# A change to a kernel

A Trainium2 kernel in raw Bass. Each change is traced through the code before it is run; then its result is given, and at the end why.

## The inputs

The reference program's inputs, by name, type and shape:

~~~text
x: float32 [64, 768]
src: int32 [2048]
dst: int32 [2048]
edge_attr_256: float32 [2048, 256]
edge_attr_32: float32 [2048, 32]
node_type_6: int32 [64]
L0_gnn_Wn: float32 [768, 768]
L0_gnn_bn: float32 [768]
L0_gnn_We: float32 [768, 256]
L0_gnn_be: float32 [768]
L0_gnn_W1: float32 [3, 768, 1536]
L0_gnn_b1: float32 [3, 768]
L0_gnn_ln_g: float32 [3, 768]
L0_gnn_ln_b: float32 [3, 768]
L0_gnn_W2: float32 [3, 768, 768]
L0_gnn_b2: float32 [3, 768]
L0_gnn_Wqkv: float32 [2304, 768]
L0_gnn_bqkv: float32 [2304]
L0_gnn_Wo: float32 [768, 768]
L0_gnn_bo: float32 [768]
L0_ffn_slots: float32 [64, 768]
L0_ffn_scale: float32 [64]
L0_ffn_fc1_weight: float32 [64, 768, 48]
L0_ffn_fc1_bias: float32 [64, 48]
L0_ffn_fc2_weight: float32 [64, 48, 768]
L0_ffn_fc2_bias: float32 [64, 768]
L0_ffn_norm_weight: float32 [768]
L1_gnn_W_type: float32 [6, 768, 768]
L1_gnn_b_type: float32 [6, 768]
L1_gnn_msg_W1: float32 [1536, 768]
L1_gnn_msg_b1: float32 [768]
L1_gnn_msg_W2: float32 [768, 768]
L1_gnn_msg_b2: float32 [768]
L1_gnn_edge_W1: float32 [32, 192]
L1_gnn_edge_b1: float32 [192]
L1_gnn_edge_W2: float32 [192, 1]
L1_gnn_edge_b2: float32 [1]
L1_gnn_agg_W1: float32 [768, 768]
L1_gnn_agg_b1: float32 [768]
L1_gnn_agg_W2: float32 [768, 768]
L1_gnn_agg_b2: float32 [768]
L1_gnn_out_W: float32 [768, 768]
L1_gnn_out_b: float32 [768]
L1_gnn_ln_g: float32 [768]
L1_gnn_ln_b: float32 [768]
L1_ffn_enc_w: float32 [768, 64]
L1_ffn_enc_b: float32 [64]
L1_ffn_sw_w: float32 [64, 8]
L1_ffn_sw_b: float32 [8]
L1_ffn_w1: float32 [8, 768, 64]
L1_ffn_b1: float32 [8, 64]
L1_ffn_w2: float32 [8, 64, 768]
L1_ffn_b2: float32 [8, 768]
~~~

## The kernel

This version passes the check below. Parts that the changes do not touch are left out, as marked.

~~~python
import concourse.bass as bass
from concourse import mybir
from contextlib import ExitStack
N = 64
E = 2048
D = 768
HALF = D // 2
P = 128
NI = D // P
NJ = NI // 2
L = 3
DE = 256
DA = 32
H4 = D // 4
HEADS = 8
DH = D // HEADS
HJ = HEADS // 2
F = 48
TYPES = 6
R = 64
X = 8
TE = E // P
NB = N * F // D
SB = N // 32
Q = D // 4
SLOT = 3 * D
RING = 14
EPS = 1e-5
# ... lines 29 to 32 left out
C_G, C_B, C_ENCB, C_SCALE = 0, L * NI, 2 * L * NI, 2 * L * NI + 1
COL_PACK = 2 * L * NI + 2
def chunk(i):
    return 3 * (i % 2) + i // 2
def load_order():
    order = [("ef", 0), ("ef", 1), ("We", 0), ("Wn", 0), ("Wn", 1)]
    for l in range(L):
        order += [(f"W1a{l}", 0), (f"W1a{l}", 1), (f"W1b{l}", 0), (f"W1b{l}", 1), (f"W2{l}", 0), (f"W2{l}", 1)]
    order += [(f"W{c}", k) for c in "qkvo" for k in range(2)]
    order += [(f"fc1{b}", k) for b in range(NB) for k in range(2)]
    order += [(f"fc2{b}", k) for b in range(NB) for k in range(2)]
    order += [(f"Wt{t}", k) for t in range(TYPES) for k in range(2)]
    order += [("Wm", k) for k in range(4)]
    order += [(w, k) for w in ("Wm2", "Wg1", "Wg2", "Wout", "w1", "w2") for k in range(2)]
    return order
def part_width(name):
    return {"ef": TE // 2 * DE, "We": 2 * D, "w1": 3 * X * R, "w2": 2 * D}.get(name, SLOT)
BY_CHUNK = [("Wt5", 1), ("Wm", 2), ("Wm", 3)]
LOADS = load_order()
LOAD = {part: k for k, part in enumerate(LOADS)}
COMBINES = ["x0", "slots", "l0", "l1", "l2", "f0", "tok", "g1", "go", "f1"]
POWERS = ["x0", "slots", "l0", "l1", "l2", "f0", "tok", "g1", "go", "f1"]
TURNS = ["x0", "edges", "slots", "l0", "l1", "l2", "nodes", "attn", "tok", "xn1", "h", "x3"]
CHAIN = ["Wm2", "Wg1", "Wg2", "Wout"]
LEFT = 2 * P
GATES = [2, 4, 6, 8]
CONSTS = ["ident", "iota", "mix", "blocks", "small", "pair", "fills", "slotmask", "probs"]
def build(nc, ins, out):
    fp32, bf16, i32, f32r = mybir.dt.float32, mybir.dt.bfloat16, mybir.dt.int32, mybir.dt.float32r
    ALU, ACT, AX = mybir.AluOpType, mybir.ActivationFunctionType, mybir.AxisListType
    ctx = ExitStack()
    with ctx:
        def sb(name, shape, dt=fp32):
            return ctx.enter_context(nc.sbuf_tensor(name, shape, dt))
        def bank(name):
            return ctx.enter_context(nc.psum_tensor(name, [P, 512], fp32))
        def sem(name):
            return ctx.enter_context(nc.semaphore(name))
        ring = sb("ring", [P, RING, SLOT])
        bias = sb("bias", [P, D])
        rows4 = sb("rows4", [P, 4, HALF])
        tail = sb("tail", [P, X + 1])
# ... lines 75 to 79 left out
        row = sb("row", [P, HALF])
        keep = sb("keep", [P, HALF])
        hrow = sb("hrow", [P, HALF])
        tmp = sb("tmp", [P, HALF])
        cols = sb("cols", [P, NI, N])
        hbias = x0
        slots = sb("slots", [P, HALF])
        x3 = slots
        slots_t = sb("slots_t", [P, NI, N])
        edges2 = sb("edges2", [P, NJ, 4, N])
        comb = sb("comb", [P, NJ, 4, N])
        cols2 = comb[:, :, :, :].rearrange("p j q n -> p (j q) n")[:, 0:NI]
        spread = sb("spread", [P, 4, N])
        idx = sb("idx", [P, 2 * TE], i32)
        idxf = sb("idxf", [P, 2 * TE])
        types = sb("types", [P, N], i32)
        typesf = sb("typesf", [P, N])
        typemask = sb("typemask", [P, TYPES, N])
        typesel = sb("typesel", [P, N])
        irow_i = sb("irow_i", [P, N], i32)
        irow = sb("irow", [P, N])
        icol_i = sb("icol_i", [P, 1], i32)
        icol = sb("icol", [P, 1])
        ramp_i = sb("ramp_i", [P, X], i32)
        ramp = sb("ramp", [P, X])
        pair = sb("pair", [P, E], f32r)
        pq = sb("pq", [P, 2, D], f32r)
        ident_b = sb("ident_b", [P, P], bf16)
        to_dst = sb("to_dst", [P, TE, N])
        ones_b = sb("ones_b", [P, 1], bf16)
        degsel = sb("degsel", [P, N])
        gatesel = sb("gatesel", [P, N])
        routesel = sb("routesel", [P, N])
        ident = sb("ident", [P, P])
        swap2 = sb("swap2", [P, P])
        sum2 = sb("sum2", [P, P])
        pairup = sb("pairup", [P, N])
        nhalf = sb("nhalf", [P, 1])
        slotmask = sb("slotmask", [P, NJ, P], bf16)
        scratch = sb("scratch", [P, 1])
        stat6 = sb("stat6", [P, 12])
        mv = sb("mv", [P, len(COMBINES), 2])
        pin = sb("pin", [P, len(POWERS)])
        pout = sb("pout", [P, len(POWERS)])
        small = sb("small", [P, 8])
        ea = sb("ea", [P, 4, P])
        ew1 = sb("ew1", [P, 4 * H4])
        gate_in = sb("gate_in", [P, TE])
        gate_z = sb("gate_z", [P, TE])
        gate_e = sb("gate_e", [P, TE])
        gate_d = sb("gate_d", [P, TE])
        gate = sb("gate", [P, TE])
        encw = sb("encw", [P, NI, R])
        sww = sb("sww", [R, X])
        big = sb("big", [P, 2048 + 4 * HALF])
        ends_b = big[:, 0:1024].bitcast(bf16).rearrange("p (t a n) -> p t a n", t=TE, a=2)
        both_b = big[:, 1024:2048].bitcast(bf16).rearrange("p (t a n) -> p t a n", t=TE, a=2)
        ehid = big[:, 2048:2048 + 4 * H4].rearrange("p (k c) -> p k c", k=2)
        eprod = big[:, 2048 + 4 * H4:2048 + 8 * H4].rearrange("p (k c) -> p k c", k=2)
        qt = big[0:DH, 0:HJ * P].rearrange("p (j n) -> p j n", j=HJ)
        kt = big[0:DH, HJ * P:2 * HJ * P].rearrange("p (j n) -> p j n", j=HJ)
        qrow = big[:, 1024:1024 + HALF]
        krow = big[:, 1408:1408 + HALF]
        vrow = big[:, 1792:1792 + HALF]
        shifted = big[:, 2176:2432].rearrange("p (j m) -> p j m", j=HJ)
        probs = big[:, 2432:2944].rearrange("p (j m) -> p j m", j=HJ)
        probs_t = big[:, 2944:3456].rearrange("p (j m) -> p j m", j=HJ)
        hid = big[:, 0:SB * HALF].rearrange("p (b c) -> p b c", b=SB)
        hid_t = big[:, SB * HALF:2 * SB * HALF].rearrange("p (b j n) -> p b j n", b=SB, j=NJ)
        mixed = big[:, 2 * SB * HALF:2 * SB * HALF + SB * Q].rearrange("p (b c) -> p b c", b=SB)
        typed = big[:, 0:TYPES * HALF].rearrange("p (t i n) -> p t i n", t=TYPES, i=NI)
        msg = big[:, 0:3 * D].rearrange("p (k c) -> p k c", k=3)
        combine_w = edges2[:, :, :, :].rearrange("p j q n -> p (j q n)")[:, 0:2 * SB * P].rearrange("p (q k n) -> p q k n", q=2, k=SB)
        dispatch_w = sb("dispatch_w", [P, P])
        soft = sb("soft", [P, N])
        soft2 = sb("soft2", [P, 1 + SB, P])
        mx = sb("mx", [P, HJ])
        ssum = sb("ssum", [P, HJ])
        rsum = sb("rsum", [P, HJ])
        enc_t = sb("enc_t", [R, 2, N])
        lg = sb("lg", [P, X])
        pe_ = sb("pe_", [P, X])
        cand = sb("cand", [P, X])
        route4 = sb("route4", [P, X // 2])
        route_pad = sb("route_pad", [N, P])
        T = [bank(f"T{k}") for k in range(3)]
        ACC = [bank(f"ACC{k}") for k in range(4)]
        SM = bank("SM")
        chain_acc = [(ACC[1], ACC[3]), (ACC[2], T[2])]
        arrived = [sem(f"arrived{k}") for k in range(RING)]
        ring_used = sem("ring_used")
        x_in, idx_in, type_in, bias_in, col_in, tail_in = (sem(n) for n in ("x_in", "idx_in", "type_in", "bias_in", "col_in", "tail_in"))
        ew1_clear = sem("ew1_clear")
        rows_made, rows_kept = sem("rows_made"), sem("rows_kept")
        slots_in, ea_in, ew1_in, encw_in, sww_in = (sem(n) for n in ("slots_in", "ea_in", "ew1_in", "encw_in", "sww_in"))
        chunk_in = {part: [sem(f"chunk_in_{part[0]}_{part[1]}_{i}") for i in range(3)] for part in BY_CHUNK}
        out_done = sem("out_done")
        consts_made, pool_link = sem("consts_made"), sem("pool_link")
        dve_link = sem("dve_link")
        stats_ready, combined, power_asked, power_done = sem("stats_ready"), sem("combined"), sem("power_asked"), sem("power_done")
        rows_ready, turned_a, turned_b, cols_a, cols_b = sem("rows_ready"), sem("turned_a"), sem("turned_b"), sem("cols_a"), sem("cols_b")
        onehots, onehot_copy, sums_made, spread_ready = sem("onehots"), sem("onehot_copy"), sem("sums_made"), sem("spread_ready")
        edges_made, edges_kept = sem("edges_made"), sem("edges_kept")
        nodes_ready, comb_made, comb_ready = sem("nodes_ready"), sem("comb_made"), sem("comb_ready")
        gate_made, gate_relu, gate_mult, gate_red = sem("gate_made"), sem("gate_relu"), sem("gate_mult"), sem("gate_red")
        gate_asked, gate_exp, gate_ready, gsum_made, gsum_ready = sem("gate_asked"), sem("gate_exp"), sem("gate_ready"), sem("gsum_made"), sem("gsum_ready")
        q_row, k_row, v_row, heads_turned, q_cols, k_cols = (sem(n) for n in ("q_row", "k_row", "v_row", "heads_turned", "q_cols", "k_cols"))
        scores_made, scores_shift, probs_made, probs_turned = sem("scores_made"), sem("scores_shift"), sem("probs_made"), sem("probs_turned")
        probs_a, probs_b, attn_made = sem("probs_a"), sem("probs_b"), sem("attn_made")
        logits_made, logits_max, soft_made, soft_ready, soft_turned = sem("logits_made"), sem("logits_max"), sem("soft_made"), sem("soft_ready"), sem("soft_turned")
        weights_act, weights_dve, mixed_made, mixed_a, mixed_b = sem("weights_act"), sem("weights_dve"), sem("mixed_made"), sem("mixed_a"), sem("mixed_b")
        hid_made, hid_turned, hid_masked, y_ready, mix_out = sem("hid_made"), sem("hid_turned"), sem("hid_masked"), sem("y_ready"), sem("mix_out")
        typed_ready, typesel_ready = sem("typed_ready"), sem("typesel_ready")
        pair_turned, pq_left, pq_round, pq_rest = (sem(n) for n in ("pair_turned", "pq_left", "pq_round", "pq_rest"))
        tail_bias = sem("tail_bias")
        left_made, left_ready, left_turned, left_cols = (sem(n) for n in ("left_made", "left_ready", "left_turned", "left_cols"))
        right_ready, right_turned, right_cols = (sem(n) for n in ("right_ready", "right_turned", "right_cols"))
        pair_ready, gathered_left, gathered_right, msg_act, msg_dve, scattered = sem("pair_ready"), sem("gathered_left"), sem("gathered_right"), sem("msg_act"), sem("msg_dve"), sem("scattered")
        enc_made, enc_ready, route_made, route_max, route_exp = sem("enc_made"), sem("enc_ready"), sem("route_made"), sem("route_max"), sem("route_exp")
        route_ready, route_turned, routesel_ready = sem("route_ready"), sem("route_turned"), sem("routesel_ready")
        w1_made, exp_ready, left_used = sem("w1_made"), sem("exp_ready"), sem("left_used")
        gelu_made, exp_turned, exp_cols, final_ready = sem("gelu_made"), sem("exp_turned"), sem("exp_cols"), sem("final_ready")
        def used(name, part=1):
            return LOAD[name, part] + 1
        def slot(name, part):
            k = LOAD[name, part]
            return ring[:, k % RING, 0:part_width(name)]
        def at(names, name):
            return names.index(name) + 1
        def halves(ap, n=HALF):
            return [(h, ap[h * N:(h + 1) * N, 0:n]) for h in range(2)]
        block = ctx.enter_context(nc.Block())
        @block.sync
        def _(sp):
            sp.dma_start(x0[:, :], ins["x"]).then_inc(x_in, 16)
            for k, (name, part) in enumerate(LOADS):
# ... lines 216 to 219 left out
                if (name, part) in BY_CHUNK:
                    for i in range(3):
                        cs = slice(i * D, (i + 1) * D)
                        sp.dma_start(slot(name, part)[:, cs], src[:, part * w:(part + 1) * w][:, cs])\
                            .then_inc(chunk_in[name, part][i], 16)
                    if (name, part) == ("Wm", 3):
                        sp.dma_start(encw[:, :, :], ins["encw"].rearrange("p (i r) -> p i r", i=NI)).then_inc(encw_in, 16)
                        sp.dma_start(sww[:, :], ins["sww"]).then_inc(sww_in, 16)
                    continue
                sp.dma_start(slot(name, part), src[:, part * w:(part + 1) * w]).then_inc(arrived[k % RING], 16)
                if (name, part) == ("Wn", 0):
                    sp.wait_ge(ew1_clear, 1)
                    for t in range(4):
                        sp.dma_start(ew1[t * DA:(t + 1) * DA, t * H4:(t + 1) * H4], ins["ew1"]).then_inc(ew1_in, 16)
                    sp.dma_start(ea[:, :, :], ins["ea"].rearrange("p (g e) -> p g e", g=4)).then_inc(ea_in, 16)
            sp.wait_ge(final_ready, 1)
            sp.dma_start(out, row[:, :]).then_inc(out_done, 16)
            sp.wait_ge(out_done, 16)
        @block.gpsimd
        def _(pool):
            links = [0]
            def link(op):
                links[0] += 1
                op.then_inc(pool_link, 1)
                pool.wait_ge(pool_link, links[0])
            made = [0]
            def done(op):
                made[0] += 1
                op.then_inc(consts_made, 1)
                pool.wait_ge(consts_made, made[0])
            def diagonal(ap, base, pattern, fill):
                return nc.gpsimd.affine_select(out=ap, in_=ap, pattern=pattern, compare_op=ALU.not_equal, fill=fill,
                                               base=base, channel_multiplier=1)
            link(nc.gpsimd.memset(ident[:, :], 0.0))
            done(diagonal(ident[:, :], 0, [[-1, P]], 1.0))
            done(nc.gpsimd.iota(irow_i[:, :], pattern=[[1, N]], base=0, channel_multiplier=0))
            link(nc.gpsimd.memset(swap2[:, :], 0.0))
            link(nc.gpsimd.memset(sum2[:, :], 0.0))
            link(nc.gpsimd.memset(nhalf[:, :], -0.5))
            link(diagonal(swap2[0:N, N:P], 0, [[-1, N]], 1.0))
            done(diagonal(swap2[N:P, 0:N], 0, [[-1, N]], 1.0))
            def power(name):
                k = POWERS.index(name)
                pool.wait_ge(power_asked, k + 1)
                nc.gpsimd.tensor_tensor(pout[:, k:k + 1], pin[:, k:k + 1], nhalf[:, :], ALU.pow).then_inc(power_done, 1)
            power("x0")
            link(nc.gpsimd.memset(spread[:, :, :], 0.0))
            link(diagonal(spread[0:N, 0, :], 0, [[-1, N]], 1.0))
            done(diagonal(spread[N:P, 2, :], 0, [[-1, N]], 1.0))
            for h in range(2):
                link(diagonal(sum2[h * N:(h + 1) * N, :].rearrange("p (a n) -> p a n", a=2), 0, [[0, 2], [-1, N]], 1.0))
            link(nc.gpsimd.iota(icol_i[:, :], pattern=[[0, 1]], base=-ROW_TYPE, channel_multiplier=1))
            link(nc.gpsimd.iota(ramp_i[:, :], pattern=[[-1, X]], base=X, channel_multiplier=0))
            link(nc.gpsimd.memset(ones_b[:, :], 1.0))
            link(nc.gpsimd.memset(degsel[:, :], 0.0))
            done(nc.gpsimd.memset(gatesel[:, :], 0.0))
            link(nc.gpsimd.memset(pairup[:, :], 0.0))
            link(diagonal(pairup[0:N, :], 0, [[-1, N]], 1.0))
            done(diagonal(pairup[N:P, :], 0, [[-1, N]], 1.0))
            done(nc.gpsimd.memset(edges2[:, :, :, :], 0.0))
            power("slots")
            link(nc.gpsimd.memset(dispatch_w[:, :], 0.0))
            link(nc.gpsimd.memset(route_pad[:, :], 0.0))
            link(nc.gpsimd.memset(slotmask[:, :, :], 1.0))
            mask4 = slotmask[:, :, :].rearrange("p j (g s) -> p j g s", g=4)
            link(nc.gpsimd.affine_select(out=mask4, in_=mask4, pattern=[[P, NJ], [HALF, 4], [-F, 32]],
                                         compare_op=ALU.is_ge, fill=0.0, base=0, channel_multiplier=1))
            done(nc.gpsimd.affine_select(out=mask4, in_=mask4, pattern=[[-P, NJ], [-HALF, 4], [F, 32]],
                                         compare_op=ALU.is_ge, fill=0.0, base=F - 1, channel_multiplier=-1))
            def gate_products(first, last):
                for u in range(first, last):
                    pool.wait_ge(gate_relu, u + 1)
                    if u >= 2:
                        pool.wait_ge(gate_red, u - 1)
                    nc.gpsimd.tensor_tensor(eprod[:, u % 2, :], ehid[:, u % 2, :], rows4[:, 3, :], ALU.mult).then_inc(gate_mult, 1)
            pool.wait_ge(rows_kept, 1)
            gate_products(0, GATES[0])
            for l in range(L):
                power(f"l{l}")
                gate_products(GATES[l], GATES[l + 1])
            pool.wait_ge(gate_red, TE // 2)
            link(nc.gpsimd.memset(combine_w, 0.0))
            done(nc.gpsimd.memset(probs, 0.0))
            for name in POWERS[POWERS.index("f0"):]:
                power(name)
        @block.tensor
        def _(pe):
            def mm(o, lhsT, rhs, start=True, stop=True):
                return nc.tensor.matmul(o, lhsT, rhs, start=start, stop=stop)
            def ready(name, part):
                k = LOAD[name, part]
                whole = [LOADS[m] not in BY_CHUNK for m in range(k % RING, k + 1, RING)]
                pe.wait_ge(arrived[k % RING], 16 * sum(whole))
            def combine(name, pieces=1):
                pe.wait_ge(stats_ready, COMBINES.index(name) + 1)
                mm(SM[:, 0:6 * pieces], ident[:, :], stat6[:, 0:6 * pieces])
                mm(SM[:, 6 * pieces:12 * pieces], swap2[:, :], stat6[:, 0:6 * pieces]).then_inc(combined, 1)
            def combine_sums(name):
                k = COMBINES.index(name)
                pe.wait_ge(stats_ready, k + 1)
                mm(SM[:, 0:1], sum2[:, :], mv[:, k, 0:1]).then_inc(combined, 1)
            def turn(name, src):
                pe.wait_ge(rows_ready, at(TURNS, name))
                for j in range(NJ):
                    o = T[j // 2][:, (j % 2) * P:(j % 2 + 1) * P]
                    last = nc.tensor.transpose(o, src[:, j * P:(j + 1) * P], ident[:, :])
                    if j == 1:
                        last.then_inc(turned_a, 1)
                last.then_inc(turned_b, 1)
            def pick(k, n=N):
                return ident[:, k:k + 1].to_broadcast([P, n])
            def add_bias(acc, k, stat=None, width=HALF, end=False):
                for h in range(2):
                    last = mm(acc[h * N:(h + 1) * N, 0:width], pick(k) if stat is None else stat,
                              bias[:, h * width:(h + 1) * width], True, end)
                return last
            def product(acc, stationary, name, turn_name=None, first=False, end=True, width=HALF, per=3, n=NI):
                for i in range(n):
                    if turn_name and i == 0:
                        pe.wait_ge(cols_a, at(TURNS, turn_name))
                    if turn_name and i == 4:
                        pe.wait_ge(cols_b, at(TURNS, turn_name))
                    if (name, i // per) in BY_CHUNK:
                        pe.wait_ge(chunk_in[name, i // per][i % per], 16)
                    elif i % per == 0:
                        ready(name, i // per)
                    w = slot(name, i // per).rearrange("p (i c) -> p i c", i=per)
                    for h in range(2):
                        last = mm(acc[h * N:(h + 1) * N, 0:width], stationary(i),
                                  w[:, i % per, h * width:(h + 1) * width], first and i == 0, end and i == n - 1)
                    if i % per == per - 1:
                        last.then_inc(ring_used, 1)
            def chunks(t):
                return lambda i: t[:, i, :]
            def edge_sums(part):
                ready("ef", part)
                ef = slot("ef", part).rearrange("p (t c) -> p t c", c=DE)
                for t in range(TE // 2):
                    tt = part * TE // 2 + t
                    h = t % 2
                    last = mm(ACC[1][h * N:(h + 1) * N, 0:DE], to_dst[:, tt, :], ef[:, t, :], tt < 2, tt >= TE - 2)
                last.then_inc(ring_used, 1)
# ... lines 362 to 367 left out
            for t in range(TE):
                mm(ACC[3][:, 0:N], both_b[:, t, :, :], ends_b[:, t, 1, :], t == 0, t == TE - 1)
            pe.wait_ge(consts_made, at(CONSTS, "small"))
            for t in range(TE):
                last = mm(ACC[3][0:1, N:2 * N], ones_b[:, :], ends_b[:, t, 1, :], t == 0, t == TE - 1)
# ... lines 373 to 394 left out
            combine_sums("slots")
            mm(ACC[3][:, 0:2 * H4], pick(ROW_EDGE2, P), bias[:, 0:2 * H4]).then_inc(rows_made, 1)
            pe.wait_ge(cols_a, at(TURNS, "edges"))
            pe.wait_ge(cols_b, at(TURNS, "edges"))
# ... lines 399 to 408 left out
            def gate_hidden(first, last):
                for u in range(first, last):
                    acc = ACC[2 + u % 2]
                    if u >= 2:
                        pe.wait_ge(gate_relu, u - 1)
                    mm(acc[:, 0:2 * H4], pick(ROW_EDGE1, P), bias[:, 0:2 * H4], True, False)
                    mm(acc[:, 0:2 * H4], ea[:, u // 2, :], ew1[:, (u % 2) * 2 * H4:(u % 2 + 1) * 2 * H4], False, True)\
                        .then_inc(gate_made, 1)
# ... lines 417 to 444 left out
            for k, (src, there) in enumerate(((qrow, q_row), (krow, k_row))):
                pe.wait_ge(there, 1)
                for j in range(HJ):
                    last = nc.tensor.transpose(T[k][0:DH, j * P:(j + 1) * P], src[:, j * DH:(j + 1) * DH], ident[:, :])
                last.then_inc(heads_turned, 1)
            pe.wait_ge(q_cols, 1)
# ... lines 451 to 457 left out
            for k in range(2):
                for j in range(2):
                    last = nc.tensor.transpose(T[k][:, j * P:(j + 1) * P], probs[:, 2 * k + j, :], ident[:, :])
                last.then_inc(probs_turned, 1)
            pe.wait_ge(v_row, 1)
# ... lines 463 to 485 left out
            for t in range(TE):
                last = mm(SM[ROW_MSG2:ROW_MSG2 + 1, 0:N], gate[:, t:t + 1], to_dst[:, t, :], t == 0, t == TE - 1)
            last.then_inc(gsum_made, 1)
            pe.wait_ge(soft_ready, 1)
            for k in range(1 + SB):
                last = nc.tensor.transpose(T[0][:, k * P:(k + 1) * P], soft2[:, k, :], ident[:, :])
            last.then_inc(soft_turned, 1)
            pe.wait_ge(weights_act, 1)
# ... lines 494 to 497 left out
            def fc1(b):
                for g in range(4):
                    mm(ACC[b][32 * g:32 * g + 32, 0:Q], pick(ROW_FC1 + b, 32), bias[:, g * Q:(g + 1) * Q], True, False)
                if b == 0:
                    pe.wait_ge(mixed_a, 1)
# ... lines 503 to 512 left out
            def turn_hidden(k):
                pe.wait_ge(hid_made, 2 * k + 2)
                for j in range(NJ):
                    last = nc.tensor.transpose(T[1 + k][:, j * P:(j + 1) * P], hid[:, k, j * P:(j + 1) * P], ident[:, :])
                last.then_inc(hid_turned, 1)
            fc1(0)
# ... lines 519 to 523 left out
            for k in range(SB):
                pe.wait_ge(hid_made, 2 * k + 2)
                for c in range(4):
                    mm(ACC[k][32 * c:32 * c + 32, 0:Q], ident[:, ROW_FC2 + 32 * k:ROW_FC2 + 32 * k + 32],
                       bias[:, c * Q:(c + 1) * Q], True, False)
                pe.wait_ge(hid_masked, k + 1)
                for g in range(4):
# ... lines 531 to 551 left out
            for f in range(2):
                mm(ACC[1 + f][N:P, 0:HALF], pick(ROW_MSG1), bias[:, f * HALF:(f + 1) * HALF], True, False)
            turn("xn1", keep)
            for t in range(TYPES):
# ... lines 556 to 560 left out
            def pq_product(k):
# ... lines 562 to 573 left out
                last.then_inc(ring_used, 1)
            banks = [(T[0], T[1]), (T[2], SM), (ACC[3], ACC[1])]
            def gather(t, f):
                if t >= 3:
                    pe.wait_ge((msg_act, msg_dve)[f], t - 2)
                for k in range(2):
                    if t == 0 and f == 1:
                        pe.wait_ge((pq_round, pq_rest)[k], 1)
                    last = mm(banks[t % 3][f][:, 0:HALF], pair[:, t * P:(t + 1) * P],
                              pq[:, k, f * HALF:(f + 1) * HALF], k == 0, k == 1)
                last.then_inc((gathered_left, gathered_right)[f], 1)
            def scatter(t):
                pe.wait_ge(msg_act, t + 1)
                pe.wait_ge(msg_dve, t + 1)
                for h in range(2):
                    last = mm(ACC[0][h * N:(h + 1) * N, 0:HALF], to_dst[:, t, :], msg[:, t % 3, h * HALF:(h + 1) * HALF],
                              t == 0, t == TE - 1)
                last.then_inc(scattered, 1)
# ... lines 592 to 601 left out
            def turn_left(src):
                n = turns[0]
                pe.wait_ge(left_ready, n + 1)
                for j in range(2):
                    last = nc.tensor.transpose(T[0][:, j * P:(j + 1) * P], src[:, j * P:(j + 1) * P], ident[:, :])
                last.then_inc(left_turned, 1)
            def turn_right(src):
                n = turns[0]
                pe.wait_ge(right_ready, n + 1)
                nc.tensor.transpose(T[1][:, 0:P], src[:, LEFT:HALF], ident[:, :]).then_inc(right_turned, 1)
                turns[0] += 1
            turns = [0]
            pe.wait_ge(gsum_ready, 1)
            def chain_bias(n, stat):
                for side, (lo, hi) in enumerate(((0, LEFT), (LEFT, HALF))):
                    for h in range(2):
                        mm(chain_acc[n % 2][side][h * N:(h + 1) * N, 0:hi - lo], stat,
                           bias[:, h * HALF + lo:h * HALF + hi], True, False)
            chain_bias(0, gatesel[:, :])
            turn_left(row)
# ... lines 622 to 645 left out
            for side in range(2):
                if side == 1:
                    pe.wait_ge(left_used, 1)
                for h in range(2):
                    c0 = h * 4 * R + side * 2 * R
                    mm(ACC[2 * side][h * N:(h + 1) * N, 0:2 * R], pick(ROW_FFN1), bias[:, c0:c0 + 2 * R], True, False)
            def keep_warm(n):
                for _ in range(n):
                    mm(T[0][:, 0:P], ident[:, :], ident[:, :])
# ... lines 655 to 665 left out
            def exp_turn(j):
                pe.wait_ge(exp_ready, j + 1)
                nc.tensor.transpose(T[j][:, 0:P], tmp[:, j * P:(j + 1) * P], ident[:, :]).then_inc(exp_turned, 1)
            for side in range(2):
                for i in range(NI):
# ... lines 671 to 676 left out
                    if side == 1 and i == 4:
                        pe.wait_ge(route_ready, 1)
                        nc.tensor.transpose(ACC[3][:, 0:N], route_pad[:, :], ident[0:N, 0:N]).then_inc(route_turned, 1)
                        exp_turn(0)
                    w = slot("w1", i // 3).rearrange("p (i c) -> p i c", i=3)
# ... lines 682 to 689 left out
            def exp_product(side, j):
                acc, lo, hi = ((ACC[1], 0, LEFT), (T[2], LEFT, HALF))[side]
                w = slot("w2", j).rearrange("p (i c) -> p i c", i=2)
                for i in range(2):
                    for h in range(2):
                        last = mm(acc[h * N:(h + 1) * N, 0:hi - lo], cols2[:, 2 * j + i, :],
                                  w[:, i, h * HALF + lo:h * HALF + hi], j == 0 and i == 0, False)
                return last
            def exp_bias(side):
                acc, lo, hi = ((ACC[1], 0, LEFT), (T[2], LEFT, HALF))[side]
                for h in range(2):
                    last = mm(acc[h * N:(h + 1) * N, 0:hi - lo], routesel[:, :], bias[:, h * HALF + lo:h * HALF + hi], False, True)
                return last
# ... lines 703 to 715 left out
        def _(dve):
            v = nc.vector
            links = [0]
            def link(op):
                links[0] += 1
                op.then_inc(dve_link, 1)
                dve.wait_ge(dve_link, links[0])
            def statistics(name, src, piece=0):
                k = COMBINES.index(name)
                v.bn_stats(stat6[:, 6 * piece:6 * piece + 6], src).then_inc(stats_ready, 1)
                dve.wait_ge(combined, k + 1)
                return v.bn_aggr(mv[:, k, :], SM[:, 0:12 * (piece + 1)])
            def moments(name, src, piece=0):
                link(statistics(name, src, piece))
                k, q = COMBINES.index(name), POWERS.index(name)
                v.tensor_scalar(pin[:, q:q + 1], mv[:, k, 1:2], EPS, None, ALU.add).then_inc(power_asked, 1)
            def root(name):
                q = POWERS.index(name)
                dve.wait_ge(power_done, q + 1)
                return pout[:, q:q + 1]
            def normalise(dst, name, src):
                r = root(name)
                k = COMBINES.index(name)
                return v.tensor_scalar(dst, src, mv[:, k, 0:1], r, ALU.subtract, ALU.mult)
            def collect(name, dst=None):
                dve.wait_ge(turned_a, at(TURNS, name))
                v.tensor_copy(cols[:, 0:4, :] if dst is None else dst, T[0][:, 0:4 * N]).then_inc(cols_a, 1)
            def sums_root(name, src, squares, least):
                k, q = COMBINES.index(name), POWERS.index(name)
                v.tensor_tensor_reduce(out=squares, in0=src, in1=src, scale=1.0, scalar=0.0, op0=ALU.mult,
                                            op1=ALU.add, accum_out=mv[:, k, 0:1]).then_inc(stats_ready, 1)
                dve.wait_ge(combined, k + 1)
                v.tensor_scalar(pin[:, q:q + 1], SM[:, 0:1], least, None, ALU.max).then_inc(power_asked, 1)
            v.memset(ew1[:, :], 0.0).then_inc(ew1_clear, 1)
            dve.wait_ge(idx_in, 16)
# ... lines 751 to 753 left out
            def onehot(o, c0):
                return v.tensor_tensor(o, idxf[:, c0:c0 + TE].unsqueeze(2).to_broadcast([P, TE, N]),
                                       irow[:, :].unsqueeze(1).to_broadcast([P, TE, N]), ALU.is_equal)
# ... lines 757 to 765 left out
            collect("x0")
            v.tensor_copy(ident_b[:, :], ident[:, :]).then_inc(onehots, 1)
            dve.wait_ge(consts_made, at(CONSTS, "blocks"))
            dve.wait_ge(sums_made, 1)
# ... lines 770 to 790 left out
            for l in range(L):
# ... lines 792 to 819 left out
                if l < L - 1:
                    last.then_inc(nodes_ready, 1)
                else:
                    last.then_inc(rows_ready, 1)
            while u < TE // 2:
# ... lines 825 to 859 left out
            v.tensor_scalar(pin[:, kf:kf + 1], mv[:, cf, 1:2], 1.0 + EPS, EPS * EPS, ALU.mult, ALU.add).then_inc(power_asked, 1)
            v.tensor_scalar(small[:, 1:2], mv[:, cf, 1:2], (1.0 + EPS) * EPS ** 2, EPS ** 4, ALU.mult, ALU.add)
            dve.wait_ge(rows_kept, 2)
            link(v.scalar_tensor_tensor(out=tmp[:, :], in0=x1[:, :], scalar=mv[:, cf, 0:1], in1=rows4[:, 0, :],
                                        op0=ALU.subtract, op1=ALU.mult))
            sums_root("tok", tmp[:, :], hrow[:, :], small[:, 1:2])
            v.tensor_scalar(keep[:, :], tmp[:, :], root("f0"), None, ALU.mult)
            v.tensor_scalar(row[:, :], tmp[:, :], root("tok"), None, ALU.mult).then_inc(rows_ready, 1)
            collect("tok")
            dve.wait_ge(logits_made, 1)
            v.tensor_reduce(small[:, 1:2], ACC[0][:, 0:N], AX.X, ALU.max, negate=True).then_inc(logits_max, 1)
            dve.wait_ge(soft_made, 1)
            link(v.reciprocal(small[:, 3:4], small[:, 2:3]))
            v.tensor_scalar(soft2[:, 0, :].rearrange("p (a n) -> p a n", a=2),
                            soft[:, :].unsqueeze(1).to_broadcast([P, 2, N]), small[:, 3:4], None, ALU.mult)
            for k in range(SB):
                last = v.tensor_scalar(soft2[:, 1 + k, :].rearrange("p (a n) -> p a n", a=4),
                                       soft[:, 32 * k:32 * k + 32].unsqueeze(1).to_broadcast([P, 4, 32]),
                                       small[:, 3:4], None, ALU.mult)
            last.then_inc(soft_ready, 1)
            dve.wait_ge(soft_turned, 1)
            v.tensor_copy(dispatch_w[N:P, N:P], T[0][N:P, N:P]).then_inc(weights_dve, 1)
            dve.wait_ge(gsum_made, 1)
            v.tensor_copy(gatesel[ROW_MSG2:ROW_MSG2 + 1, :], SM[ROW_MSG2:ROW_MSG2 + 1, 0:N]).then_inc(gsum_ready, 1)
            dve.wait_ge(mixed_made, 1)
            v.tensor_copy(cols[:, 0:4, :], T[1][:, 0:4 * N].rearrange("p (i n) -> p i n", n=N)).then_inc(mixed_a, 1)
# ... lines 886 to 914 left out
            v.tensor_tensor(pq[:, 1, HALF:D], ACC[2][:, 0:HALF], pq[:, 0, HALF:D].bitcast(fp32), ALU.subtract)\
                .then_inc(pq_rest, 1)
            second = [T[1], SM, ACC[1]]
            for t in range(TE):
                dve.wait_ge(gathered_right, t + 1)
# ... lines 920 to 923 left out
            def left_out(n):
                dve.wait_ge(left_turned, n + 1)
                v.tensor_copy((cols, cols2)[n % 2][:, 0:4, :], T[0][:, 0:LEFT]).then_inc(left_cols, 1)
# ... lines 927 to 929 left out
            for n, name in enumerate(CHAIN[:-1]):
                for side, cs in enumerate((slice(0, LEFT), slice(LEFT, HALF))):
                    if side == 0:
                        dve.wait_ge(left_made, n + 1)
                        dve.wait_ge(right_turned, n + 1)
                    else:
                        dve.wait_ge(ring_used, used(name))
                    acc = chain_acc[n % 2][side][:, 0:cs.stop - cs.start]
                    if name == "Wm2":
                        op = v.tensor_copy(row[:, cs], acc)
                    elif name == "Wg1":
                        op = v.tensor_scalar(row[:, cs], acc, 0.0, None, ALU.max)
                    else:
                        op = v.tensor_tensor(row[:, cs], acc, hbias[:, cs], ALU.add)
                    op.then_inc(left_ready if side == 0 else right_ready, 1)
                    if side == 0:
                        left_out(n + 1)
# ... lines 947 to 949 left out
            dve.wait_ge(left_used, 1)
            v.bn_stats(stat6[:, 0:6], tmp[:, 0:LEFT])
            dve.wait_ge(ring_used, used("Wout"))
            link(v.tensor_tensor(tmp[:, LEFT:HALF], acc[1][:, 0:HALF - LEFT], keep[:, LEFT:HALF], ALU.add))
# ... lines 954 to 965 left out
            dve.wait_ge(route_made, 1)
            link(v.tensor_tensor(lg[:, :], T[2][:, 0:X], tail[:, 0:X], ALU.add))
            link(v.tensor_reduce(small[:, 7:8], lg[:, :], AX.X, ALU.max))
            link(v.scalar_tensor_tensor(out=cand[:, :], in0=lg[:, :], scalar=small[:, 7:8], in1=ramp[:, :],
                                        op0=ALU.is_equal, op1=ALU.mult))
            link(v.tensor_reduce(mx[:, 0:1], cand[:, :], AX.X, ALU.max))
            for h in range(2):
                rows = slice(h * N, (h + 1) * N)
                v.tensor_scalar(route4[rows, :], cand[rows, 4 * h:4 * h + 4], mx[rows, 0:1], None, ALU.is_equal)
            v.tensor_scalar(route_pad[:, ROW_FFN2:ROW_FFN2 + X], cand[0:N, :], mx[0:N, 0:1], None, ALU.is_equal)\
                .then_inc(route_ready, 1)
            dve.wait_ge(route_ready, 1)
            for j in range(2):
                dve.wait_ge(gelu_made, j + 1)
                cs = slice(2 * j * R, 2 * (j + 1) * R)
                v.tensor_tensor(tmp[:, cs].rearrange("p (e r) -> p e r", e=2), hrow[:, cs].rearrange("p (e r) -> p e r", e=2),
                                route4[:, 2 * j:2 * j + 2].unsqueeze(2).to_broadcast([P, 2, R]), ALU.mult).then_inc(exp_ready, 1)
# ... lines 983 to 985 left out
            v.tensor_copy(routesel[:, :], ACC[3][:, 0:N]).then_inc(routesel_ready, 1)
            v.tensor_scalar(small[:, 4:5], small[:, 7:8], -1.0, None, ALU.mult).then_inc(route_max, 1)
            dve.wait_ge(route_exp, 1)
            link(v.reciprocal(small[:, 6:7], small[:, 5:6]))
            dve.wait_ge(left_made, len(CHAIN) + 1)
            v.scalar_tensor_tensor(out=row[:, 0:LEFT], in0=ACC[1][:, 0:LEFT], scalar=small[:, 6:7], in1=x3[:, 0:LEFT],
                                   op0=ALU.mult, op1=ALU.add)
            dve.wait_ge(ring_used, used("w2"))
            v.scalar_tensor_tensor(out=row[:, LEFT:HALF], in0=T[2][:, 0:HALF - LEFT], scalar=small[:, 6:7], in1=x3[:, LEFT:HALF],
                                   op0=ALU.mult, op1=ALU.add).then_inc(final_ready, 1)
        @block.scalar
        def _(act):
            a = nc.scalar
            def copy(dst, src):
                return a.activation(dst, src, ACT.Copy)
            def collect(name, dst=None):
                act.wait_ge(turned_b, at(TURNS, name))
                copy(cols[:, 4:6, :] if dst is None else dst,
                     T[1][:, 0:2 * N].rearrange("p (i n) -> p i n", n=N)).then_inc(cols_b, 1)
            act.dma_start(idx[:, :], ins["idx"]).then_inc(idx_in, 16)
            act.dma_start(bias[:, :], ins["bias"]).then_inc(bias_in, 16)
            act.dma_start(slots[:, :], ins["slots"]).then_inc(slots_in, 16)
            act.dma_start(colp[:, :], ins["colp"]).then_inc(col_in, 16)
# ... lines 1009 to 1025 left out
            def gate_hidden(first, last):
                for u in range(first, last):
                    act.wait_ge(gate_made, u + 1)
                    if u >= 2:
                        act.wait_ge(gate_mult, u - 1)
                    a.activation(ehid[:, u % 2, :], ACC[2 + u % 2][:, 0:2 * H4], ACT.Relu).then_inc(gate_relu, 1)
            gate_hidden(0, GATES[0])
            for l in range(L):
                gate_hidden(GATES[l], GATES[l] + 1)
                act.wait_ge(turned_a, at(TURNS, f"l{l}"))
                for i in range(4):
                    op = a.activation(cols[:, i, :], T[0][:, i * N:(i + 1) * N], ACT.Relu,
                                      scale=colp[:, C_G + l * NI + i:C_G + l * NI + i + 1],
                                      bias=colp[:, C_B + l * NI + i:C_B + l * NI + i + 1])
                op.then_inc(cols_a, 1)
                gate_hidden(GATES[l] + 1, GATES[l + 1])
            collect("nodes")
            act.wait_ge(gate_asked, 1)
            a.activation(gate_e[:, :], gate_z[:, :], ACT.Exp, scale=-1.0).then_inc(gate_exp, 1)
            act.wait_ge(ring_used, used("Wq"))
            copy(qrow, ACC[0][:, 0:HALF]).then_inc(q_row, 1)
# ... lines 1047 to 1052 left out
            for h in range(2):
                rows = slice(h * N, (h + 1) * N)
                a.activation(probs[rows, :, h * N:(h + 1) * N], shifted[rows, :, :], ACT.Exp, scale=DH ** -0.5)\
                    .then_inc(probs_made, 1)
            act.wait_ge(probs_turned, 2)
# ... lines 1058 to 1063 left out
            act.wait_ge(logits_max, 1)
            a.activation(soft[:, :], ACC[0][:, 0:N], ACT.Exp, bias=small[:, 1:2], accum_out=small[:, 2:3]).then_inc(soft_made, 1)
            act.wait_ge(soft_turned, 1)
            copy(dispatch_w[0:N, 0:N], T[0][0:N, N:P]).then_inc(weights_act, 1)
            act.wait_ge(mixed_made, 1)
            copy(cols[:, 4:6, :], T[2][:, 0:2 * N].rearrange("p (i n) -> p i n", n=N)).then_inc(mixed_b, 1)
            for c in range(4):
                rows = slice(32 * c, 32 * c + 32)
                copy(combine_w[rows, c % 2, :, c // 2 * N:(c // 2 + 1) * N],
                     T[0][rows, P:(1 + SB) * P].rearrange("p (k n) -> p k n", k=SB)[:, :, 0:N]).then_inc(weights_act, 1)
            for b in range(NB):
                act.wait_ge(ring_used, used(f"fc1{b}"))
                a.activation(hid[:, b // 2, b % 2 * Q:(b % 2 + 1) * Q], ACC[b][:, 0:Q], ACT.Gelu).then_inc(hid_made, 1)
            for k in range(SB):
                act.wait_ge(ring_used, used(f"fc2{2 * k + 1}"))
                copy(mixed[:, k, :], ACC[k][:, 0:Q]).then_inc(y_ready, 1)
            collect("xn1")
            collect("h")
            act.wait_ge(ring_used, used("Wm", 3))
            copy(pq[:, 0, HALF:D], ACC[2][:, 0:HALF]).then_inc(pq_round, 1)
            first = [T[0], T[2], ACC[3]]
            act.wait_ge(gate_ready, 1)
            for t in range(TE):
                act.wait_ge(gathered_left, t + 1)
                if t >= 3:
                    act.wait_ge(scattered, t - 2)
                a.activation(msg[:, t % 3, 0:HALF], first[t % 3][:, 0:HALF], ACT.Relu, scale=gate[:, t:t + 1]).then_inc(msg_act, 1)
            act.wait_ge(scattered, TE)
            act.wait_ge(left_ready, 1)
            copy(row[:, LEFT:HALF], ACC[0][:, LEFT:HALF]).then_inc(right_ready, 1)
            for n in range(len(CHAIN)):
                act.wait_ge(right_turned, n + 1)
                copy((cols, cols2)[n % 2][:, 4:6, :], T[1][:, 0:2 * N].rearrange("p (i n) -> p i n", n=N)).then_inc(right_cols, 1)
            collect("x3")
            for j in range(2):
                if j == 0:
                    act.wait_ge(w1_made, 1)
                else:
                    act.wait_ge(ring_used, used("w1"))
                a.activation(hrow[:, 2 * j * R:2 * (j + 1) * R], ACC[2 * j][:, 0:2 * R], ACT.Gelu).then_inc(gelu_made, 1)
            act.wait_ge(route_max, 1)
            a.activation(pe_[:, :], lg[:, :], ACT.Exp, bias=small[:, 4:5], accum_out=small[:, 5:6]).then_inc(route_exp, 1)
def _weight(w, groups=1):
    import numpy as np
    rows, cols = w.shape
    n = rows // P
    half = n // 2
    order = [half * (i % 2) + i // 2 for i in range(n)]
    return np.ascontiguousarray(w.reshape(n, P, cols)[order].transpose(1, 0, 2)).reshape(P, n * cols)
def _halves(x):
    import numpy as np
    return np.ascontiguousarray(x.reshape(N, 2, HALF).transpose(1, 0, 2)).reshape(P, HALF)
def kernel(**inputs):
    import numpy as np
    import concourse.bacc as bacc
    from concourse.bass_utils import run_bass_kernel_spmd
    g = {k: np.asarray(v) for k, v in inputs.items()}
    a = {"x": _halves(g["x"]), "slots": _halves(g["L0_ffn_slots"])}
    a["idx"] = np.concatenate([g["src"].reshape(P, TE), g["dst"].reshape(P, TE)], axis=1)
    a["types"] = g["node_type_6"].reshape(1, N)
    a["ef"] = g["edge_attr_256"].reshape(P, TE * DE)
    a["ea"] = np.ascontiguousarray(g["edge_attr_32"].reshape(P, 4, 4, DA).transpose(2, 3, 1, 0)).reshape(P, 4 * P)
    a["ew1"] = g["L1_gnn_edge_W1"]
    a["We"] = np.ascontiguousarray(g["L0_gnn_We"].T.reshape(2, P, D).transpose(1, 0, 2)).reshape(P, 2 * D)
    a["Wn"] = _weight(g["L0_gnn_Wn"].T)
    for l in range(L):
        w = g["L0_gnn_W1"][l].T
        a[f"W1a{l}"], a[f"W1b{l}"], a[f"W2{l}"] = _weight(w[:D]), _weight(w[D:]), _weight(g["L0_gnn_W2"][l].T)
    for k, c in enumerate("qkv"):
        a[f"W{c}"] = _weight(g["L0_gnn_Wqkv"][k * D:(k + 1) * D].T)
    a["Wo"] = _weight(g["L0_gnn_Wo"].T)
    fc1 = g["L0_ffn_fc1_weight"].reshape(SB, 4, 2, 4, D, F).transpose(0, 2, 4, 1, 3, 5).reshape(NB, D, D)
    fc2 = g["L0_ffn_fc2_weight"].reshape(NB, NI, P, D).transpose(0, 2, 1, 3).reshape(NB, P, NI * D)
    for b in range(NB):
        a[f"fc1{b}"] = _weight(fc1[b])
# ... lines 1139 to 1141 left out
    both = [_weight(w).reshape(P, NI, 2, HALF) for w in (g["L1_gnn_msg_W1"][:D], g["L1_gnn_msg_W1"][D:])]
# ... lines 1143 to 1148 left out
    a["sww"] = g["L1_ffn_sw_w"]
    bias = np.zeros((P, D), np.float32)
    bias[ROW_BE], bias[ROW_BN], bias[ROW_BO] = g["L0_gnn_be"], g["L0_gnn_bn"], g["L0_gnn_bo"]
    bias[ROW_B1:ROW_B1 + L], bias[ROW_B2:ROW_B2 + L] = g["L0_gnn_b1"], g["L0_gnn_b2"]
    bias[ROW_BQKV:ROW_BQKV + 3] = g["L0_gnn_bqkv"].reshape(3, D)
    bias[ROW_FC1:ROW_FC1 + NB] = g["L0_ffn_fc1_bias"].reshape(SB, 4, 2, 4, F).transpose(0, 2, 1, 3, 4).reshape(NB, D)
    bias[ROW_TYPE:ROW_TYPE + TYPES] = g["L1_gnn_b_type"]
    bias[ROW_MSG1], bias[ROW_MSG2] = g["L1_gnn_msg_b1"], g["L1_gnn_msg_b2"]
    bias[ROW_AGG1], bias[ROW_AGG2], bias[ROW_OUT] = g["L1_gnn_agg_b1"], g["L1_gnn_agg_b2"], g["L1_gnn_out_b"]
    bias[ROW_FFN1, 0:X * R] = g["L1_ffn_b1"].reshape(X * R)
    bias[ROW_EDGE1, 0:H4] = g["L1_gnn_edge_b1"]
    bias[ROW_EDGE1, H4:2 * H4] = g["L1_gnn_edge_b1"]
    bias[ROW_NORM], bias[ROW_LNG], bias[ROW_LNB] = g["L0_ffn_norm_weight"], g["L1_gnn_ln_g"], g["L1_gnn_ln_b"]
    bias[ROW_EDGE2, 0:2 * H4] = np.concatenate([g["L1_gnn_edge_W2"].reshape(H4)] * 2)
    bias[ROW_FFN2:ROW_FFN2 + X] = g["L1_ffn_b2"]
    bias[ROW_FC2:ROW_FC2 + N] = g["L0_ffn_fc2_bias"]
    a["bias"] = bias
    a["tail"] = np.concatenate([g["L1_ffn_sw_b"], g["L1_gnn_edge_b2"]]).reshape(1, X + 1)
    colp = np.zeros((P, COL_PACK), np.float32)
# ... lines 1168 to 1178 left out
    for name, v in a.items():
        v = np.ascontiguousarray(v)
        arrays[f"in_{name}"] = v
        ins[name] = nc.dram_tensor(f"in_{name}", v.shape, mybir.dt.from_np(v.dtype), kind="ExternalInput").ap()
    out = nc.dram_tensor("out", (P, HALF), mybir.dt.float32, kind="ExternalOutput").ap()
# ... lines 1184 to 1188 left out
~~~

## The check

Each version is built for the chip and then run in the instruction-level simulator with its race detector on. The run must end, and the outputs must be finite and agree with the reference within bounds. A version can fail by a data race, a semaphore race, a deadlock, NaN or inf, wrong values, a read of memory that it has not written, or a refusal by the build. The simulator fills memory that was never written with NaN and refuses most reads of bytes that still belong to an earlier tile.

## Change 1, to the kernel above

~~~diff
--- before.py
+++ after.py
@@ -111,7 +111,6 @@
         gatesel = sb("gatesel", [P, N])
         routesel = sb("routesel", [P, N])
         ident = sb("ident", [P, P])
-        swap2 = sb("swap2", [P, P])
         sum2 = sb("sum2", [P, P])
         pairup = sb("pairup", [P, N])
         nhalf = sb("nhalf", [P, 1])
@@ -253,11 +252,11 @@
             link(nc.gpsimd.memset(ident[:, :], 0.0))
             done(diagonal(ident[:, :], 0, [[-1, P]], 1.0))
             done(nc.gpsimd.iota(irow_i[:, :], pattern=[[1, N]], base=0, channel_multiplier=0))
-            link(nc.gpsimd.memset(swap2[:, :], 0.0))
             link(nc.gpsimd.memset(sum2[:, :], 0.0))
             link(nc.gpsimd.memset(nhalf[:, :], -0.5))
-            link(diagonal(swap2[0:N, N:P], 0, [[-1, N]], 1.0))
-            done(diagonal(swap2[N:P, 0:N], 0, [[-1, N]], 1.0))
+            for h in range(2):
+                last = diagonal(sum2[h * N:(h + 1) * N, :].rearrange("p (a n) -> p a n", a=2), 0, [[0, 2], [-1, N]], 1.0)
+                (done if h else link)(last)
             def power(name):
                 k = POWERS.index(name)
                 pool.wait_ge(power_asked, k + 1)
@@ -266,8 +265,6 @@
             link(nc.gpsimd.memset(spread[:, :, :], 0.0))
             link(diagonal(spread[0:N, 0, :], 0, [[-1, N]], 1.0))
             done(diagonal(spread[N:P, 2, :], 0, [[-1, N]], 1.0))
-            for h in range(2):
-                link(diagonal(sum2[h * N:(h + 1) * N, :].rearrange("p (a n) -> p a n", a=2), 0, [[0, 2], [-1, N]], 1.0))
             link(nc.gpsimd.iota(icol_i[:, :], pattern=[[0, 1]], base=-ROW_TYPE, channel_multiplier=1))
             link(nc.gpsimd.iota(ramp_i[:, :], pattern=[[-1, X]], base=X, channel_multiplier=0))
             link(nc.gpsimd.memset(ones_b[:, :], 1.0))
@@ -312,8 +309,10 @@
                 pe.wait_ge(arrived[k % RING], 16 * sum(whole))
             def combine(name, pieces=1):
                 pe.wait_ge(stats_ready, COMBINES.index(name) + 1)
-                mm(SM[:, 0:6 * pieces], ident[:, :], stat6[:, 0:6 * pieces])
-                mm(SM[:, 6 * pieces:12 * pieces], swap2[:, :], stat6[:, 0:6 * pieces]).then_inc(combined, 1)
+                for h in range(2):
+                    rows = slice(h * N, (h + 1) * N)
+                    last = mm(SM[:, 6 * pieces * h:6 * pieces * (h + 1)], sum2[rows, :], stat6[rows, 0:6 * pieces])
+                last.then_inc(combined, 1)
             def combine_sums(name):
                 k = COMBINES.index(name)
                 pe.wait_ge(stats_ready, k + 1)
~~~

### Trace

1. The diff in order.
 - Hunk 1 drops the SBUF tensor `swap2` [128,128].
 - Hunk 2 (Pool) drops the memset and two diagonals of `swap2`. It builds the two diagonals of `sum2` there instead, h=0 with `link`, h=1 with `done`. It touches `pool_link`, `consts_made`.
 - Hunk 3 (Pool) drops the later `sum2` loop, two links after the `spread` block.
 - Hunk 4 (TensorE) changes `combine`. Two matmuls with K=128 (`ident`, `swap2`) become two with K=64, over `sum2[rows, :]` and `stat6[rows, ...]`. Both write bank SM, with one `combined` increment on the last.

2. Do the `consts_made` positions still match `CONSTS`? In the new order `ident` gives 1, `irow_i` gives 2, the h=1 diagonal of `sum2` gives 3 ("mix"), and `spread[N:P, 2, :]` gives 4 ("blocks"). `gatesel` gives 5, `pairup` 6, `edges2` 7, `slotmask` 8 and `probs` 9. The old third increment was the second `swap2` diagonal. Each `done` also waits on its own count, so every value keeps one meaning.

3. Is `sum2` complete at count 3? `link(nc.gpsimd.memset(sum2[:, :], 0.0))` waits for completion, then comes the `nhalf` link. For h=0, `(done if h else link)(last)` takes `link` and waits; for h=1 it takes `done`. The helper `link` uses `links[0]` for both increment and wait, so removing two links and moving two does not disturb the numbering. The memset is therefore finished before either diagonal reads it. The Trainium skill's GPSIMD reference asks for such a semaphore wait when another core's bytes are read, and each step here has one.

4. What does `sum2` hold? The pattern `[[0, 2], [-1, N]]` over [64, 2, 64] gives p - n in each of the two column blocks, and the 1.0 goes where p == n. For both halves this makes sum2[k, m] = 1 exactly where k mod 64 == m mod 64. The expression is the same one as in the removed loop, with the same base, multiplier and partition start.

5. Does `combine` have the data before "x0"? The wait for the constants before the first combine is in the left-out lines, so it cannot be quoted. Its old operand `swap2` was finished at count 3 and `sum2` is now finished at the same count. Any wait that covered the former covers the latter. `nhalf` is also still written and linked before `power("x0")`.

6. Could the moved work form a cycle? Pool reaches `power("x0")` after count 3 and waits for `power_asked >= 1`. That comes from VectorE after `combined >= 1`, which needs `stats_ready` and the constants. No new wait was added before it except the self-waits of the moved `sum2` diagonals, and no old wait left with the removed lines except the self-waits of `swap2` and the old `sum2` site. The later user `combine_sums("slots")` reads `sum2`, finished earlier now than before. This chain advances.

7. Are the new matmul values right? With pieces=1 and h=0, the contraction over k=0..63 gives SM[m, 0:6] = stat6[m mod 64]. With h=1, k=64..127 gives SM[m, 6:12] = stat6[64 + m mod 64]. Previously partition 70 had its own record first and partition 6's second; now partition 6's record comes first. Partitions 0 to 63 keep their order. `bn_aggr(mv[:, k, :], SM[:, 0:12])` aggregates both records either way, so only rounding could move. With pieces=2 the ranges are 0:12 and 12:24, and the read is `SM[:, 0:24]`. Both ranges are fully written.

8. Are the operands legal? `sum2[64:128, :]` is [64,128] and `stat6[64:128, 0:6]` is [64,6], both from partition 64. The dtypes are fp32 in SBUF and the output is [128,6] in PSUM. The start partition 64 is a permitted row position. The operands agree in their partitions, so no refusal shows there.

9. What about the `start=True` flag on both? The second clears written-bits for the whole SM bank in the four quadrants, but not data. The first result in columns 0:6 stays and nothing accumulates onto it afterwards. The second matmul overwrites columns 6:12. Written-bits cause no wrong sum.

10. Is the order of the two writes into SM sufficient? Before the change both matmuls used all 128 rows of the array, so they belonged to one row group and followed each other. Now h=0 has K=64 from partition 0 and h=1 has K=64 from partition 64. That is two different row tiles, each 64 rows by 128 columns. The Trainium skill (TensorE page) says matmuls whose operands lie in distinct row groups run concurrently, about 4 ns apart, although they start and end in program order. Start order therefore does not keep the second out while the first drains.

11. Do the two share a bank and a quadrant? The outputs are `SM[:, 0:6]` and `SM[:, 6:12]`: one 2 KiB bank, partitions 0..127, so all four quadrants are shared. Disjoint columns do not help, because the PSUM page of the Trainium skill counts collisions by bank and quadrant. It says that different row tiles may not access the same PSUM bank at the same time and that software must synchronise them. The measured case raises `PSUM_COLLISION` from four fp32 columns per matmul upward. Here there are 6 columns, or 12 for two pieces.

12. Does any line order them? In the loop the first `mm` carries no `then_inc`, and no `pe.wait_ge` stands between the trips. The only wait is `pe.wait_ge(stats_ready, COMBINES.index(name) + 1)` before both. `last.then_inc(combined, 1)` fires on h=1 only and protects the VectorE reader, not one write from the other. No line closes this. The pair recurs in every use of `combine`.

13. Is the increment on h=1 sound for the reader? Matmuls complete in program order by the same skill, so `combined` implies both are finished. VectorE reads SM after `dve.wait_ge(combined, k + 1)`. The reader side holds.

14. Does any printed matmul already pair row tiles in one bank? The printed half-split ones split the output partitions (`acc[h * N:(h + 1) * N, ...]`) with K=128, which are column tiles with disjoint partitions. The transpose of `route_pad` has K=64 but writes ACC[3], and `exp_turn(0)` after it writes T[0]. Thus the changed pair is a new kind of access among the printed lines.

15. Is `swap2` used elsewhere? The printed lines show only the removed uses. SBUF shrinks by 512 bytes per partition, so space is no issue.

16. Weighing: constants, counts, values and reader order all hold. The one open fault is the unordered pair of row-tile writes into bank SM, first met at the first record combine, "x0". The remaining doubt is whether the race detector follows concurrency inside TensorE; if it does not, the values would agree. The forecast is a PSUM bank conflict.

Verdict before the run: it fails with a data race (chance of passing: 33 in 100).

### Result

The version failed with a data race.

~~~text
PsumBankConflict: PSUM bank conflict (core 0): PE WRITE(SM) and the earlier PE WRITE(SM) both use PSUM bank 7, partitions 0-31, and nothing orders them: the earlier instruction is PE instruction #1 and engine PE is only synchronized with PE instructions through #0. PSUM collision: two Tensor Engine matmuls from different row tiles (stationary operands at SBUF partitions 0 and 64, tiling mode 64x128) write the same PSUM bank quadrant (partitions 0-127 and 0-127) without ordering. The PE array runs different row tiles of one tiling mode concurrently; on trn2 this is NRT error 1004 (PSUM_COLLISION) at 4 or more fp32 columns per matmul and silently wrong sums at 1-2 columns.
Prior Instruction I-322 :  PE Matmult wait:S[stats_ready]>=1 out=[dt.float32@SM_set:[[512, 128], [1, 6]]] in=[dt.float32@stat6_set:[[12, 64], [1, 6]], dt.float32@sum2_set:[[128, 64], [1, 128]]] start_tensor_calc=True stop_tensor_calc=True tile_size=(64, 128) tile_position=(0, 0) 
Current Instruction I-323 :  PE Matmult out=[dt.float32@SM_set+6:[[512, 128], [1, 6]]] in=[dt.float32@stat6_set+768:[[12, 64], [1, 6]], dt.float32@sum2_set+8192:[[128, 64], [1, 128]]] start_tensor_calc=True stop_tensor_calc=True tile_size=(64, 128) tile_position=(64, 0)  update:S[combined]++1
~~~

## Trying a fix

Steps 10 to 12 found it: I-322 and I-323 are the h=0 and h=1 matmuls of `combine`, tiles (0, 0) and (64, 0), both writing bank 7 unordered. A completion wait or an explicit drain between them can order them; `bn_aggr` here reads both records adjacent in SM, which as written excludes separate banks.

~~~diff
--- before.py
+++ after.py
@@ -176,4 +176,5 @@
         consts_made, pool_link = sem("consts_made"), sem("pool_link")
         dve_link = sem("dve_link")
+        pe_link = sem("pe_link")
         stats_ready, combined, power_asked, power_done = sem("stats_ready"), sem("combined"), sem("power_asked"), sem("power_done")
         rows_ready, turned_a, turned_b, cols_a, cols_b = sem("rows_ready"), sem("turned_a"), sem("turned_b"), sem("cols_a"), sem("cols_b")
@@ -308,4 +309,5 @@
                 whole = [LOADS[m] not in BY_CHUNK for m in range(k % RING, k + 1, RING)]
                 pe.wait_ge(arrived[k % RING], 16 * sum(whole))
+            ordered = [0]
             def combine(name, pieces=1):
                 pe.wait_ge(stats_ready, COMBINES.index(name) + 1)
@@ -313,4 +315,8 @@
                     rows = slice(h * N, (h + 1) * N)
                     last = mm(SM[:, 6 * pieces * h:6 * pieces * (h + 1)], sum2[rows, :], stat6[rows, 0:6 * pieces])
+                    if h == 0:
+                        ordered[0] += 1
+                        last.then_inc(pe_link, 1)
+                        pe.wait_ge(pe_link, ordered[0])
                 last.then_inc(combined, 1)
             def combine_sums(name):
~~~

The h=0 matmul now increments `pe_link` on completion and TensorE waits for that count before issuing h=1, so the row tiles cannot overlap. The next `combine` follows through `combined`, VectorE and `stats_ready`. The wait depends only on an instruction already issued, so it adds no cycle, and `ordered` counts calls across `combine_sums`. One more semaphore is needed, likely within the 256 on the core, of which some are reserved. Left-out users of SM or a hidden fault remain the small risk. Chance of passing: 90 in 100.

The patched version passed the check.

The run confirms that a completion wait between the two matmuls removes the conflict and that the outputs stay within bounds; the patched version was not run on a chip. The patch cures the fault and keeps `swap2` out. It gives up the overlap of the two row tiles in each `combine` and takes one more semaphore, which the build accepted. Two full-height operands, such as `ident` and `swap2` before the change, need no wait, so a wait is not the only cure.

## Why change 1 failed

The deciding rule is in the message and in the skill's PSUM page: software must order two row tiles of one tiling mode that write one bank × quadrant. Before the change, both matmuls contracted over 128 partitions from start 0 and used the same full-height tile, so queue order sufficed.

A chip would be harmed: the skill reports an error at four or more columns from different row tiles. This kernel on a chip is not run.

The trace in hindsight. Steps 10 to 12 decided it; steps 11 and 12 hold, and so does the conclusion of step 10.

Step 10 has a false detail: "so they belonged to one row group". A row group is a 32-row strip, so each K=128 matmul spans all four; they share one full-height row tile.

Step 5 rests on a left-out wait for the constants, as it says; the patched version passed with `sum2` as the operand. The doubt in step 16, whether the detector follows concurrency inside TensorE, is settled: it does. The changed record order in step 7 kept the outputs within bounds in the patched version.

To carry over. When two matmuls run on different row tiles, as when a full 128-row matmul is split by its contraction rows, check whether their outputs share a PSUM bank and quadrant without a wait between them. Disjoint columns and in-order issue do not protect such a pair when both are in one tiling mode.
